# A change to a kernel

A Trainium2 kernel in raw Bass. Each change is traced through the code before it is run; then its result is given, and at the end why.

## The inputs

From the reference program:

~~~python
kernel_name = 'mk_flamingo_gated_d2_seqx_r4_7d18ed'
~~~

The reference program's inputs, by name, type and shape:

~~~text
x: float32 [4, 512, 256]
ctx_1024: float32 [4, 1024, 256]
mask_BxSxS2_ik0: int32 [4, 512, 1024]
g_xattn: float32 [2]
g_ffn: float32 [2]
L0_ffn_ln1_g: float32 [256]
L0_ffn_ln1_b: float32 [256]
L0_ffn_Wqkv: float32 [256, 768]
L0_ffn_Wproj: float32 [256, 256]
L0_ffn_ln2_g: float32 [256]
L0_ffn_ln2_b: float32 [256]
L0_ffn_Wgate: float32 [256, 8]
L0_ffn_W1: float32 [8, 256, 1024]
L0_ffn_b1: float32 [8, 1024]
L0_ffn_W2: float32 [8, 1024, 256]
L0_ffn_b2: float32 [8, 256]
L1_xattn_Wq: float32 [256, 256]
L1_xattn_Wk: float32 [256, 256]
L1_xattn_Wv: float32 [256, 256]
L1_xattn_Wo: float32 [256, 256]
L1_ffn_w_gate: float32 [704, 256]
L1_ffn_w_up: float32 [704, 256]
L1_ffn_w_down: float32 [256, 704]
~~~

## The kernel

This version passes the check below. Parts that the changes do not touch are left out, as marked.

~~~python
import numpy as np
# ... lines 2 to 8 stand in the diff
QT = S // P
KT = SK // P
NT = B * QT
DH = D // P
NBLK, RB = 32, 33
PADI = NBLK * RB
PITCH = RB + 1
SLOTS = S + NBLK
CH = 16
NCH = SLOTS // CH
ROW = SLOTS * PITCH
# ... lines 20 to 23 left out
    return bass.AP(tensor=t.tensor, offset=t.offset + offset, ap=dims)
# ... lines 25 to 33 left out
def layer_norm(nc, es, x_sb, out_sb, name):
# ... lines 35 to 38 left out
    stats_done = es.enter_context(nc.semaphore(f"{name}_stats_done"))
    var_done = es.enter_context(nc.semaphore(f"{name}_var_done"))
    std_done = es.enter_context(nc.semaphore(f"{name}_std_done"))
    rstd_done = es.enter_context(nc.semaphore(f"{name}_rstd_done"))
    with nc.Block() as block:
        @block.vector
        def _(dve):
            for t in range(NT):
                nc.vector.bn_stats(stats[:, t, :], x_sb[:, t, :]).then_inc(stats_done, 1)
# ... lines 48 to 51 left out
            nc.vector.tensor_scalar(std[:, :], mv[:, :, 1], EPS, None, ALU.add).then_inc(var_done, 1)
# ... lines 53 to 59 left out
        def _(act):
            act.wait_ge(var_done, NT + 1)
            nc.scalar.activation(std[:, :], std[:, :], ACT.Sqrt).then_inc(std_done, 1)
def transpose_tokens(nc, es, src, dst, ident, name, scale=None, bias=None, mul=1.0):
    ps = [es.enter_context(nc.psum_tensor(f"{name}_ps{i}", [P, 512], F32)) for i in range(2)]
    turned = es.enter_context(nc.semaphore(f"{name}_turned"))
    copied = es.enter_context(nc.semaphore(f"{name}_copied"))
    groups = src.shape[1] // 4
    with nc.Block() as block:
        @block.tensor
        def _(pe):
            for n in range(groups * DH):
# ... lines 72 to 74 left out
                for q in range(4):
                    last = nc.tensor.transpose(ps[n % 2][:, q * P:(q + 1) * P],
# ... lines 77 to 90 left out
def dtw_block(nc, d, x_sb, ident, ctxT):
    dist = nc.dram_tensor("dist", [P, ROW], F32).ap()
    path = nc.dram_tensor("path", [P, ROW], BF16).ap()
    with ExitStack() as es:
        xnT = es.enter_context(nc.sbuf_tensor("xnT", [P, DH, B * S], F32))
# ... lines 96 to 102 left out
def dtw_distances(nc, d, xnT, ctxT, dist):
    with ExitStack() as es:
        sq = es.enter_context(nc.sbuf_tensor("sq", [P, 2, 2, 512], F32))
        ones2 = es.enter_context(nc.sbuf_tensor("ones2", [P, 2, 2], F32))
        add2 = es.enter_context(nc.sbuf_tensor("add2", [2, 2], F32))
        rows_i = es.enter_context(nc.sbuf_tensor("rows_i", [2, B, PADI], F32))
        rows_j = es.enter_context(nc.sbuf_tensor("rows_j", [2, B, S], F32))
        stage = es.enter_context(nc.sbuf_tensor("stage", [P, SLOTS, PITCH], F32))
        ps_n = [es.enter_context(nc.psum_tensor(f"ps_n{i}", [P, 512], F32)) for i in range(2)]
# ... lines 112 to 120 left out
        stored = es.enter_context(nc.semaphore("d_stored"))
# ... lines 122 to 133 left out
            def _(sp):
                sp.dma_start(ones2[:], d["c_ones2"]).then_inc(consts, 16)
                sp.dma_start(add2[:], d["c_add2"]).then_inc(consts, 16)
            @block.gpsimd
            def _(pool):
                nc.gpsimd.memset(rows_i[:, :, :], 1.0).then_inc(filled, 1)
                pool.wait_ge(filled, 1)
                nc.gpsimd.memset(rows_i[0:1, :, SK:PADI], FAR2).then_inc(filled, 1)
                nc.gpsimd.memset(stage[:, S:SLOTS, :], FAR).then_inc(filled, 1)
                nc.gpsimd.memset(stage[:, 0:S, 0], FAR).then_inc(filled, 1)
# ... lines 144 to 181 left out
            def _(dve):
                for k in range(RB):
                    dve.wait_ge(prod, k + 1)
                    nc.vector.tensor_scalar(stage[:, 0:S, 1 + k], ps_d[k % 2][:, :], 0.0, None,
                                            ALU.max).then_inc(clipped, 1)
            @block.scalar
            def _(act):
                for k in range(RB):
                    act.wait_ge(clipped, k + 1)
                    nc.scalar.activation(stage[:, 0:S, 1 + k], stage[:, 0:S, 1 + k], ACT.Sqrt).then_inc(rooted, 1)
            @block.sync
            def _(sp):
                sp.wait_ge(rooted, RB)
                sp.dma_start(dist.rearrange("p (s k) -> p s k", k=PITCH), stage[:, :, :]).then_inc(stored, 16)
                sp.wait_ge(stored, 16)
def dtw_path(nc, d, dist, path):
    with ExitStack() as es:
        def sb(name, shape, dt):
            return es.enter_context(nc.sbuf_tensor(name, shape, dt))
        def sem(name):
            return es.enter_context(nc.semaphore(name))
# ... lines 203 to 209 left out
        up = [sb(f"up{i}", [P, CH, RB], BF16) for i in range(2)]
# ... lines 211 to 214 left out
        ruled, coded, kept = sem("ruled"), sem("coded"), sem("kept")
# ... lines 216 to 277 left out
    def sb(name, shape, dt):
        return es.enter_context(nc.sbuf_tensor(name, shape, dt))
    def sem(name):
        return es.enter_context(nc.semaphore(name))
    on = [sb(f"on{i}", [P, CH, PITCH], BF16) for i in range(2)]
    up = [sb(f"bup{i}", [P, CH + 1, PITCH], BF16) for i in range(2)]
# ... lines 284 to 306 left out
        def _(pool):
            nc.gpsimd.memset(code_all[:, SLOTS - 1:SLOTS + 1, :], 0.0).then_inc(b_end, 1)
            nc.gpsimd.memset(up_all[:, SLOTS - 1:SLOTS + 1, :], 0.0).then_inc(b_end, 1)
# ... lines 310 to 363 left out
        def sb(name, shape, dt):
            return es.enter_context(nc.sbuf_tensor(name, shape, dt))
        def sem(name):
            return es.enter_context(nc.semaphore(name))
        onp = sb("onp", [P, S, PITCH], BF16)
        rows = sb("ctx_rows", [P, RB, D], F32)
# ... lines 370 to 372 left out
        ps = [es.enter_context(nc.psum_tensor(f"ps_e{i}", [P, 512], F32)) for i in range(4)]
        got_path, got_rows, zeroed, split = sem("got_path"), sem("got_rows"), sem("zeroed"), sem("split")
        gated, summed, added = sem("gated"), sem("summed"), sem("e_added")
# ... lines 376 to 390 left out
            def _(pool):
                nc.gpsimd.memset(rows[:, :, :], 0.0).then_inc(zeroed, 1)
            @block.scalar
            def _(act):
                act.wait_ge(gated, 16)
                nc.scalar.activation(gate[:], gate[:], ACT.Tanh).then_inc(gated, 1)
# ... lines 397 to 442 left out
        self.nc, self.es, self.stage = nc, es, stage
        self.sems = []
    def sb(self, name, shape, dt=F32):
        return self.es.enter_context(self.nc.sbuf_tensor(f"{self.stage}_{name}", shape, dt))
    def ps(self, name, shape, dt=F32):
        return self.es.enter_context(self.nc.psum_tensor(f"{self.stage}_{name}", shape, dt))
    def sem(self, name):
        s = self.es.enter_context(self.nc.semaphore(f"{self.stage}_{name}"))
        self.sems.append(s)
        return s
    def clear(self):
        for s in self.sems:
            self.nc.gpsimd.sem_clear(s)
        self.nc.all_engine_barrier()
def project_tokens(nc, nm, jobs):
    ps = [nm.ps(f"proj{i}", [P, 512]) for i in range(2)]
    done, kept = nm.sem("proj_done"), [nm.sem("proj_kept0"), nm.sem("proj_kept1")]
# ... lines 460 to 472 left out
            def _(dve):
                for n, (out, lhs, rhs, view) in enumerate(jobs):
                    if n % 2 == 0:
                        dve.wait_ge(done, n + 1)
                        nc.vector.tensor_copy(out, view(ps[n % 2])).then_inc(kept[0], 1)
# ... lines 478 to 505 left out
        def _(pool):
            for n, (src, stk, slots, scale, rest) in enumerate(jobs):
                pool.wait_ge(second, n + 1)
                a, b = slots[1]
                nc.gpsimd.tensor_copy(stk[:, :, b * HD:(b + 1) * HD], stk[:, :, a * HD:(a + 1) * HD])
        @block.scalar
        def _(act):
            for n, (src, stk, slots, scale, rest) in enumerate(jobs):
                act.wait_ge(first, n + 1)
                a = slots[0][0]
                for b in slots[0][1:]:
                    nc.scalar.copy(stk[:, :, b * HD:(b + 1) * HD], stk[:, :, a * HD:(a + 1) * HD])
def turn_stacks(nc, nm, identb, jobs):
    ps = [nm.ps(f"turn{i}", [STK, 1024], BF16) for i in range(2)]
    turned, kept = nm.sem("turn_done"), [nm.sem("turn_kept0"), nm.sem("turn_kept1")]
    units = []
# ... lines 522 to 542 left out
        def _(dve):
            copies(dve, 0, nc.vector.tensor_copy)
        @block.scalar
        def _(act):
            copies(act, 1, nc.scalar.copy)
# ... lines 548 to 555 left out
    NE = 4
# ... lines 557 to 724 left out
def project_out(nc, nm, ident, attn, w, add):
    ps = [nm.ps(f"at{i}", [P, 512]) for i in range(2)]
    py = [nm.ps(f"ay{i}", [P, 512]) for i in range(2)]
    aT = nm.sb("attnT", [P, DH, QT * P])
    turned, kept, done, added = nm.sem("at_turned"), nm.sem("at_kept"), nm.sem("at_done"), nm.sem("at_added")
    with nc.Block() as block:
        @block.tensor
        def _(pe):
            for h in range(DH):
                for t in range(QT):
                    last = nc.tensor.transpose(ps[h][:, t * P:(t + 1) * P], attn[:, t, h * P:(h + 1) * P], ident[:, :])
                last.then_inc(turned, 1)
            pe.wait_ge(kept, DH)
            for t in range(QT):
                if t >= 2:
                    pe.wait_ge(added, t - 1)
                for h in range(DH):
                    last = nc.tensor.matmul(py[t % 2][:, 0:D], aT[:, h, t * P:(t + 1) * P], w[:, h, :],
# ... lines 743 to 745 left out
        def _(act):
            for h in range(DH):
                act.wait_ge(turned, h + 1)
                nc.scalar.copy(aT[:, h, :], ps[h][:, :]).then_inc(kept, 1)
        @block.vector
        def _(dve):
            for t in range(QT):
                dve.wait_ge(done, t + 1)
                add(t, py[t % 2][:, 0:D]).then_inc(added, 1)
def self_attention(nc, d, x_sb, y_sb, ident, identb):
    with ExitStack() as es:
        hT = es.enter_context(nc.sbuf_tensor("l0_hT", [P, DH, B * S], F32))
        vecs = es.enter_context(nc.sbuf_tensor("l0_vecs", [P, 2, DH], F32))
# ... lines 759 to 763 left out
        got = es.enter_context(nc.semaphore("l0_got"))
# ... lines 765 to 777 left out
        with ExitStack() as es1:
            layer_norm(nc, es1, x_sb, y_sb, "l0a")
            hn = es1.enter_context(nc.sbuf_tensor("l0_hn", [P, NT, D], F32))
# ... lines 781 to 783 left out
        sb = Names(nc, es, "l0")
# ... lines 785 to 792 left out
            def _(dve):
                nc.vector.memset(kT[STK:STK + MAXR, :, :], 1.0)
                nc.vector.memset(vt[:, :, :, HD:HD + 1], 1.0)
                nc.vector.memset(vt[:, :, :, HD + 1:VW], 0.0)
        with nc.Fori(0, B) as b:
# ... lines 798 to 804 left out
            with ExitStack() as e1:
# ... lines 806 to 810 left out
                rotated, summed = nm.sem("rotated"), nm.sem("rsummed")
                src = qkv[:, :, :].rearrange("p t (h c e) -> p (t h) c e", h=NH, c=3)
# ... lines 813 to 828 left out
                    def _(act):
                        nc.scalar.copy(vt[:, :, :, 0:HD].rearrange("p t h e -> p (t h) e"), src[:, :, 2, :])
# ... lines 831 to 835 left out
            with ExitStack() as e1:
                nm = Names(nc, e1, "l0a")
                attend(nc, nm, ident, identb, qT, kT, vt, attn, S, True,
                       lambda qt, f: tri_q[:, 512 - (qt + 1) * P:512], lambda kt: tri_k[:, :])
                nm.clear()
            with ExitStack() as e1:
                nm = Names(nc, e1, "l0o")
                def add(t, prod):
                    y = y_sb[:, bass.ds(b * QT + t, 1), :].rearrange("p o d -> p (o d)")
                    return nc.vector.tensor_tensor(y, prod, y, ALU.add)
                project_out(nc, nm, ident, attn, wproj, add)
                nm.clear()
# ... lines 848 to 878 stand in the diff
            @block.sync
            def _(sp):
# ... lines 881 to 892 stand in the diff
                                                wg[:, h, :], start=(h == 0), stop=(h == DH - 1))
                last.then_inc(scored, 1)
                pe.wait_ge(masked, 1)
                n = NT * NEXP
                nc.tensor.matmul(pc[:, 0:n], tri[:, :], mask[:, :, :].rearrange("p t e -> p (t e)"), start=True,
# ... lines 898 to 916 stand in the diff
                nc.scalar.activation(e[:, :, :], g[:, :, :], ACT.Exp).then_inc(exped, 1)
            @block.vector
            def _(dve):
                count = [0]
                def then(i):
                    count[0] += 1
                    i.then_inc(step, 1)
                    dve.wait_ge(step, count[0])
                tt, ts = nc.vector.tensor_tensor, nc.vector.tensor_scalar
                dve.wait_ge(scored, 1)
                lg = ps[:, 0:NT * NEXP].rearrange("p (t e) -> p t e", e=NEXP)
                then(nc.vector.tensor_reduce(m[:, :], lg, AX.X, ALU.max))
                tt(g[:, :, :], lg, per_token(m), ALU.subtract).then_inc(lowered, 1)
                dve.wait_ge(exped, 1)
                then(nc.vector.tensor_reduce(s[:, :], e[:, :, :], AX.X, ALU.add))
# ... lines 932 to 948 stand in the diff
                    if t < NT - 1:
                        then(i)
# ... lines 951 to 1044 stand in the diff
        gate = nm.sb("gate", [P, 2])
        got, gated = nm.sem("got"), nm.sem("gated")
        with nc.Block() as block:
            @block.sync
            def _(sp):
                sp.dma_start(gate[:], ap_of(d[name], 0, [[0, P], [1, 2]])).then_inc(got, 16)
            @block.scalar
            def _(act):
                act.wait_ge(got, 16)
                nc.scalar.activation(gate[:], gate[:], ACT.Tanh).then_inc(gated, 1)
            @block.vector
            def _(dve):
                dve.wait_ge(gated, 1)
# ... lines 1058 to 1068 stand in the diff
                def _(sp):
                    for i, n in enumerate(("L0_ffn_ln2_g", "L0_ffn_ln2_b")):
                        for h in range(DH):
                            sp.dma_start(vecs[:, i, h:h + 1],
                                         d[n][h * P:(h + 1) * P].rearrange("(p o) -> p o", o=1)).then_inc(got, 16)
                    sp.wait_ge(got, 64)
            hn = es1.enter_context(nc.sbuf_tensor("moe_hn", [P, NT, D], F32))
# ... lines 1076 to 1083 stand in the diff
        hT = es.enter_context(nc.sbuf_tensor("xa_hT", [P, DH, B * S], F32))
        w = {n: es.enter_context(nc.sbuf_tensor(f"xa_{n}", [P, DH, D], F32)) for n in ("wqT", "wkT", "wvT", "woT")}
        gate = es.enter_context(nc.sbuf_tensor("xa_gate", [P, 2], F32))
        got, gated = es.enter_context(nc.semaphore("xa_got")), es.enter_context(nc.semaphore("xa_gated"))
        with nc.Block() as block:
            @block.sync
            def _(sp):
                for n, t in w.items():
                    sp.dma_start(t[:], d[n].rearrange("(h p) n -> p h n", p=P)).then_inc(got, 16)
                sp.dma_start(gate[:], ap_of(d["g_xattn"], 0, [[0, P], [1, 2]])).then_inc(got, 16)
                sp.wait_ge(got, 80)
            @block.scalar
            def _(act):
                act.wait_ge(got, 80)
                nc.scalar.activation(gate[:], gate[:], ACT.Tanh)
# ... lines 1099 to 1102 left out
        sb = Names(nc, es, "xa")
# ... lines 1104 to 1111 left out
            def _(dve):
                nc.vector.memset(kT[STK:STK + MAXR, :, :], 1.0)
                nc.vector.memset(vt[:, :, :, HD:HD + 1], 1.0)
                nc.vector.memset(vt[:, :, :, HD + 1:VW], 0.0)
        with nc.Fori(0, B) as b:
            with ExitStack() as e0:
                mask = e0.enter_context(nc.sbuf_tensor("xa_mask", [P, QT, SK], I32))
                nm = Names(nc, e0, "xam")
                pm = [nm.ps(f"mt{i}", [P, 1024], BF16) for i in range(2)]
                mgot, biased, turned, kept = nm.sem("got"), nm.sem("biased"), nm.sem("turned"), nm.sem("kept")
                with nc.Block() as block:
                    @block.sync
                    def _(sp):
                        sp.dma_start(mask[:, :, :], d["mask_BxSxS2_ik0"][bass.ds(b, 1)].rearrange(
                            "o (t p) k -> p (o t) k", p=P)).then_inc(mgot, 16)
                    @block.vector
                    def _(dve):
                        dve.wait_ge(mgot, 16)
                        for t in range(QT):
                            nc.vector.tensor_scalar(bias_q[:, t, :], mask[:, t, :], 0.0, NEG, ALU.is_equal,
                                                    ALU.mult).then_inc(biased, 1)
                    @block.tensor
                    def _(pe):
                        pe.wait_ge(biased, QT)
                        for n in range(KT // 2):
                            if n >= 2:
                                pe.wait_ge(kept, n - 1)
                            for i in range(2):
                                for t in range(QT):
                                    kt = 2 * n + i
                                    last = nc.tensor.transpose(pm[n % 2][:, (i * QT + t) * P:(i * QT + t + 1) * P],
# ... lines 1143 to 1145 left out
                    def _(act):
                        for n in range(KT // 2):
                            act.wait_ge(turned, n + 1)
                            nc.scalar.copy(bias_k[:, 2 * n:2 * n + 2, :],
                                           pm[n % 2][:, :].rearrange("p (i s) -> p i s", i=2)).then_inc(kept, 1)
# ... lines 1151 to 1215 left out
    signed, absed, step, graded, done = nm.sem("signed"), nm.sem("absed"), nm.sem("step"), nm.sem("graded"), nm.sem("done")
# ... lines 1217 to 1226 left out
            def then(i):
                count[0] += 1
                i.then_inc(step, 1)
                dve.wait_ge(step, count[0])
# ... lines 1231 to 1288 left out
    ps = [nm.ps(f"tr{i}", [P, 512]) for i in range(4)]
    turned, kept = nm.sem("tr_turned"), [nm.sem("tr_kept0"), nm.sem("tr_kept1")]
    with nc.Block() as block:
        @block.tensor
        def _(pe):
            for n, (src, dst) in enumerate(jobs):
                r, c = src.shape
                if n >= 4:
                    pe.wait_ge(kept[n % 2], (n - 4) // 2 + 1)
                nc.tensor.transpose(ps[n % 4][0:c, 0:r], src, ident[0:r, 0:r]).then_inc(turned, 1)
# ... lines 1299 to 1305 left out
        def _(dve):
            copies(dve, 0, nc.vector.tensor_copy)
        @block.scalar
        def _(act):
            copies(act, 1, nc.scalar.copy)
def fp4_ffn(nc, d, x_sb, ident):
    with ExitStack() as es:
# ... lines 1313 to 1318 left out
            wr = nm.sb("rows", [P, 2, FPAD, D])
            wq = nm.sb("rowsq", [P, 2, FPAD, D])
            dr = nm.sb("down", [P, DH, FI])
            dq = nm.sb("downq", [P, DH, FI])
            got = nm.sem("got")
# ... lines 1324 to 1336 left out
                def _(act):
                    act.wait_ge(got, 96)
                    nc.scalar.activation(gate[:], gate[:], ACT.Tanh)
# ... lines 1340 to 1368 left out
        with nc.Fori(0, B) as b, ExitStack() as e0:
            hid = e0.enter_context(nc.sbuf_tensor("ff_hid", [P, QT, FI], F32))
            hq = e0.enter_context(nc.sbuf_tensor("ff_hq", [P, QT, FI], F32))
            with ExitStack() as e1:
# ... lines 1373 to 1380 left out
                with nc.Block() as block:
                    @block.tensor
                    def _(pe):
                        pe.wait_ge(static, 1)
                        for n, (t, f) in enumerate(units):
                            if n >= 4:
                                pe.wait_ge(mixed, n - 3)
                            for i, ps in enumerate((pg, pu)):
                                for h in range(DH):
                                    last = nc.tensor.matmul(ps[n % 4][:, 0:HALF], xb[:, h, t * P:(t + 1) * P],
# ... lines 1391 to 1414 left out
            with ExitStack() as e1:
                nm = Names(nc, e1, "ffd")
                hqT = nm.sb("hqT", [P, 2, FPAD, P])
                pt = [nm.ps(f"t{i}", [P, 1024]) for i in range(2)]
                py = [nm.ps(f"y{i}", [P, 512]) for i in range(2)]
                turned, kept, down, added = nm.sem("turned"), nm.sem("kept"), nm.sem("down"), nm.sem("added")
                last_rows = FI - (FPAD - 1) * P
                with nc.Block() as block:
                    @block.tensor
                    def _(pe):
                        def turn(t):
                            if t >= 2:
                                pe.wait_ge(kept, 2 * (t - 1))
                            for c in range(FPAD):
                                r = P if c < FPAD - 1 else last_rows
                                last = nc.tensor.transpose(pt[t % 2][0:r, c * P:(c + 1) * P], hq[:, t, c * P:c * P + r],
                                                           ident[:, :])
                            last.then_inc(turned, 1)
                        def product(t):
# ... lines 1434 to 1436 left out
                            for c in range(FPAD):
                                r = P if c < FPAD - 1 else last_rows
                                last = nc.tensor.matmul(py[t % 2][:, 0:D], hqT[0:r, t % 2, c, :], wd[0:r, c, :],
# ... lines 1440 to 1447 left out
                    def _(act):
                        for t in range(QT):
                            act.wait_ge(turned, t + 1)
                            if t >= 2:
                                act.wait_ge(down, t - 1)
                            n = FPAD - 1
                            nc.scalar.copy(hqT[:, t % 2, 0:n, :],
                                           pt[t % 2][:, 0:n * P].rearrange("p (c s) -> p c s", s=P)).then_inc(kept, 1)
                            nc.scalar.copy(hqT[0:last_rows, t % 2, n, :],
                                           pt[t % 2][0:last_rows, n * P:(n + 1) * P]).then_inc(kept, 1)
                    @block.vector
                    def _(dve):
                        for t in range(QT):
                            dve.wait_ge(down, t + 1)
                            x = x_sb[:, bass.ds(b * QT + t, 1), :].rearrange("p o d -> p (o d)")
                            nc.vector.scalar_tensor_tensor(x, py[t % 2][:, 0:D], gate[:, 1:2], x, ALU.mult,
                                                           ALU.add).then_inc(added, 1)
# ... lines 1465 to 1475 left out
def constants():
# ... lines 1477 to 1492 left out
    c["c_identb"] = bf16_bits(np.eye(P, dtype=np.float32))
    inv = 1.0 / 10000.0 ** (np.arange(0, HD, 2, dtype=np.float32) / np.float32(HD))
    ang = np.arange(S, dtype=np.float32)[:, None] * inv.astype(np.float32)
    tab = np.stack([np.sin(ang), np.cos(ang)]).astype(np.float32)
    tab = tab.reshape(2, QT, P, 1, HD // 2).transpose(2, 0, 1, 3, 4)
    c["c_rope"] = np.ascontiguousarray(np.broadcast_to(tab, (P, 2, QT, NH, HD // 2)).reshape(P, 2, QT * NH, HD // 2))
    tri = np.where(np.arange(P)[None, :] <= np.arange(P)[:, None], 0, NEG).astype(np.float32)
    c["c_tri_q"] = bf16_bits(np.concatenate([np.zeros((P, 512 - P), np.float32), tri], 1))
# ... lines 1501 to 1506 stand in the diff
    with ExitStack() as es:
        ctx_nat = es.enter_context(nc.sbuf_tensor("ctx_nat", [P, B * KT, D], F32))
        came = es.enter_context(nc.semaphore("inputs_came"))
        with nc.Block() as block:
            @block.sync
            def _(sp):
                sp.dma_start(x_sb[:], x_src.rearrange("b (t p) d -> p (b t) d", p=P)).then_inc(came, 16)
                sp.dma_start(ident[:], d["c_ident"]).then_inc(came, 16)
                sp.dma_start(identb[:], d["c_identb"].bitcast(BF16)).then_inc(came, 16)
                sp.wait_ge(came, 64)
            @block.scalar
            def _(act):
                act.dma_start(ctx_nat[:], d["ctx_1024"].rearrange("b (t p) d -> p (b t) d", p=P)).then_inc(came, 16)
            @block.gpsimd
            def _(pool):
                nc.gpsimd.memset(ctxT[:, :, :, SK:PADI], 0.0)
        transpose_tokens(nc, es, ctx_nat, lambda g, h: ctxT[:, g // 2, h, (g % 2) * 512:(g % 2) * 512 + 512],
                         ident, "cT")
def build(nc, d, out, phases=("dtw", "l0", "xa", "ffn")):
    with ExitStack() as es:
        x_sb = es.enter_context(nc.sbuf_tensor("x_sb", [P, NT, D], F32))
        ident = es.enter_context(nc.sbuf_tensor("ident", [P, P], F32))
        identb = es.enter_context(nc.sbuf_tensor("identb", [P, P], BF16))
        ctxT = es.enter_context(nc.sbuf_tensor("ctxT", [P, B, DH, PADI], F32))
        load_all(nc, d, x_sb, ident, identb, ctxT, d["x"])
        clear_released(nc)
        if "dtw" in phases:
            dtw_block(nc, d, x_sb, ident, ctxT)
            clear_released(nc)
        if "l0" in phases:
            with ExitStack() as es1:
                y_sb = es1.enter_context(nc.sbuf_tensor("y_sb", [P, NT, D], F32))
                self_attention(nc, d, x_sb, y_sb, ident, identb)
                clear_released(nc)
                moe(nc, d, x_sb, y_sb, ident)
                clear_released(nc)
        if "xa" in phases:
            cross_attention(nc, d, x_sb, ident, identb, ctxT)
            clear_released(nc)
        if "ffn" in phases:
            fp4_ffn(nc, d, x_sb, ident)
            clear_released(nc)
        stored = es.enter_context(nc.semaphore("out_stored"))
        with nc.Block() as block:
            @block.sync
            def _(sp):
                sp.dma_start(out.rearrange("b (t p) d -> p (b t) d", p=P), x_sb[:]).then_inc(stored, 16)
                sp.wait_ge(stored, 16)
# ... lines 1555 to 1570 left out
~~~

## The check

Each version is built for the chip and then run in the instruction-level simulator with its race detector on. The run must end, and the outputs must be finite and agree with the reference within bounds. A version can fail by a data race, a semaphore race, a deadlock, NaN or inf, wrong values, a read of memory that it has not written, or a refusal by the build. The simulator fills memory that was never written with NaN and refuses most reads of bytes that still belong to an earlier tile. The race detector takes semaphore waits and drains, with what follows from them, as order. Queue order serves between TensorE's matmuls and transposes, except in the row-tile case below; on another engine it does not order a compute instruction's write after an earlier compute instruction's read, whatever the distance. It also counts as data races, when nothing orders them, two engines on one PSUM bank and 32-partition quadrant, reads included; two matmuls from different row tiles of one tiling mode into one bank and quadrant; and two Pool instructions in which different Q7 cores both read or both write the same 16 partitions, the cores being counted from each operand's start partition. A wait on an engine's compute instruction covers its earlier compute instructions. Most reads of SBUF or PSUM bytes last written under another tensor's name are refused, padding included.

## Change 1, to the kernel above

~~~diff
--- before.py
+++ after.py
@@ -2,7 +2,7 @@
 import concourse.bass as bass
 from concourse import mybir
 from contextlib import ExitStack
-F32, BF16, I32, I8 = mybir.dt.float32, mybir.dt.bfloat16, mybir.dt.int32, mybir.dt.int8
+F32, BF16, I32, U32, I8 = mybir.dt.float32, mybir.dt.bfloat16, mybir.dt.int32, mybir.dt.uint32, mybir.dt.int8
 ALU, ACT, AX = mybir.AluOpType, mybir.ActivationFunctionType, mybir.AxisListType
 P = 128
 B, S, D, SK = 4, 512, 256, 1024
@@ -848,31 +848,32 @@
 NEXP, FF = 8, 4 * D
 CAP = -(-2 * B * S // NEXP)
 FC = FF // P
-def route(nc, es, d, y_sb, h2T, gatew):
+FULL = 1 << 16
+def route(nc, d, h2T, hn, xs, slots, gates):
     with ExitStack() as es1:
         nm = Names(nc, es1, "rt")
         wg = nm.sb("wg", [P, DH, NEXP])
         tri = nm.sb("tri", [P, P])
         ones = nm.sb("ones", [P, P])
-        ident = nm.sb("ident", [P, P])
         rank = nm.sb("rank", [P, NT, NEXP])
-        b2 = nm.sb("b2", [NEXP, D])
+        base = nm.sb("base", [P, NT, NEXP])
+        zeros = nm.sb("zeros", [P, 8, D])
         g = nm.sb("g", [P, NT, NEXP])
         e = nm.sb("e", [P, NT, NEXP])
         eq = nm.sb("eq", [P, NT, NEXP])
-        hot = [nm.sb(f"hot{i}", [P, NT, NEXP]) for i in range(2)]
+        hot = nm.sb("hot", [P, 2, NT, NEXP])
         mask = nm.sb("mask", [P, NT, NEXP])
         before = nm.sb("before", [P, NT, NEXP])
+        val = nm.sb("val", [P, 3, NT, NEXP])
+        pick = nm.sb("pick", [P, 2, 3, NT, NEXP])
+        got_f = nm.sb("slotf", [P, 2, 2, NT])
         m = nm.sb("m", [P, NT])
         s = nm.sb("s", [P, NT])
-        gwT = nm.sb("gwT", [NEXP, NT * P])
         ps = nm.ps("lg", [P, 512])
         pc = nm.ps("cum", [P, 512])
-        pt = [nm.ps(f"gT{i}", [NEXP, 512]) for i in range(2)]
-        pb = [nm.ps(f"gb{i}", [P, 512]) for i in range(2)]
         got, scored, lowered, exped = nm.sem("got"), nm.sem("scored"), nm.sem("lowered"), nm.sem("exped")
-        step, masked, counted, weighted = nm.sem("step"), nm.sem("masked"), nm.sem("counted"), nm.sem("weighted")
-        turned, kept, biased, added = nm.sem("turned"), nm.sem("kept"), nm.sem("biased"), nm.sem("added")
+        step, masked, counted, indexed = nm.sem("step"), nm.sem("masked"), nm.sem("counted"), nm.sem("indexed")
+        zeroed, cleared, sent = nm.sem("zeroed"), nm.sem("cleared"), nm.sem("sent")
         def per_token(t):
             return ap_of(t[:, :], 0, [t[:, :].ap[0], [1, NT], [0, NEXP]])
         with nc.Block() as block:
@@ -881,12 +882,26 @@
                 sp.dma_start(wg[:], d["L0_ffn_Wgate"].rearrange("(h p) n -> p h n", p=P)).then_inc(got, 16)
                 sp.dma_start(tri[:], d["c_tri"]).then_inc(got, 16)
                 sp.dma_start(ones[:], d["c_ones"]).then_inc(got, 16)
-                sp.dma_start(ident[:], d["c_ident"]).then_inc(got, 16)
                 sp.dma_start(rank[:], d["c_rank"]).then_inc(got, 16)
-                sp.dma_start(b2[:], d["L0_ffn_b2"]).then_inc(got, 16)
+                sp.dma_start(base[:], d["c_base"]).then_inc(got, 16)
+                sp.wait_ge(zeroed, 1)
+                for q in range(NEXP * CAP // (8 * P)):
+                    sp.dma_start(xs[q * 8 * P:(q + 1) * 8 * P, :].rearrange("(p r) k -> p r k", p=P),
+                                 zeros[:, :, :]).then_inc(cleared, 16)
+            @block.gpsimd
+            def _(pool):
+                nc.gpsimd.memset(zeros[:, :, :], 0.0).then_inc(zeroed, 1)
+                pool.wait_ge(cleared, 16 * (NEXP * CAP // (8 * P)))
+                pool.wait_ge(indexed, 1)
+                for t in range(NT):
+                    for c in range(2):
+                        nc.gpsimd.indirect_dma_start(
+                            xs[:, :], bass.IndirectOffsetOnAxis(slots[:, c, 0, t:t + 1], 0), hn[:, t, :], None,
+                            bounds_check=NEXP * CAP - 1, oob_is_err=False).then_inc(sent, 16)
+                pool.wait_ge(sent, 16 * 2 * NT)
             @block.tensor
             def _(pe):
-                pe.wait_ge(got, 96)
+                pe.wait_ge(got, 80)
                 for t in range(NT):
                     for h in range(DH):
                         last = nc.tensor.matmul(ps[:, t * NEXP:(t + 1) * NEXP], h2T[:, h, t * P:(t + 1) * P],
@@ -898,19 +913,6 @@
                                  stop=False)
                 nc.tensor.matmul(pc[:, 0:n], ones[:, :], before[:, :, :].rearrange("p t e -> p (t e)"), start=False,
                                  stop=True).then_inc(counted, 1)
-                pe.wait_ge(weighted, 1)
-                for q in range(NT // 4):
-                    if q >= 2:
-                        pe.wait_ge(kept, q - 1)
-                    for i in range(4):
-                        last = nc.tensor.transpose(pt[q % 2][:, i * P:(i + 1) * P], gatew[:, 4 * q + i, :], ident[:, :])
-                    last.then_inc(turned, 1)
-                for t in range(NT):
-                    pe.wait_ge(kept, t // 4 + 1)
-                    if t >= 2:
-                        pe.wait_ge(added, t - 1)
-                    nc.tensor.matmul(pb[t % 2][:, 0:D], gwT[:, t * P:(t + 1) * P], b2[:, :], start=True,
-                                     stop=True).then_inc(biased, 1)
             @block.scalar
             def _(act):
                 act.wait_ge(lowered, 1)
@@ -932,17 +934,17 @@
                 then(nc.vector.reciprocal(s[:, :], s[:, :]))
                 then(tt(g[:, :, :], e[:, :, :], per_token(s), ALU.mult))
                 then(nc.vector.tensor_copy(e[:, :, :], g[:, :, :]))
-                dve.wait_ge(got, 96)
+                dve.wait_ge(got, 80)
                 for i in range(2):
                     then(nc.vector.tensor_reduce(m[:, :], e[:, :, :], AX.X, ALU.max))
                     then(tt(eq[:, :, :], e[:, :, :], per_token(m), ALU.is_equal))
                     then(tt(eq[:, :, :], eq[:, :, :], rank[:, :, :], ALU.mult))
                     then(nc.vector.tensor_reduce(m[:, :], eq[:, :, :], AX.X, ALU.max))
-                    then(tt(hot[i][:, :, :], eq[:, :, :], per_token(m), ALU.is_equal))
+                    then(tt(hot[:, i, :, :], eq[:, :, :], per_token(m), ALU.is_equal))
                     if i == 0:
-                        then(nc.vector.scalar_tensor_tensor(e[:, :, :], hot[0][:, :, :], -2.0, e[:, :, :], ALU.mult,
+                        then(nc.vector.scalar_tensor_tensor(e[:, :, :], hot[:, 0, :, :], -2.0, e[:, :, :], ALU.mult,
                                                             ALU.add))
-                then(tt(mask[:, :, :], hot[0][:, :, :], hot[1][:, :, :], ALU.add))
+                then(tt(mask[:, :, :], hot[:, 0, :, :], hot[:, 1, :, :], ALU.add))
                 then(nc.vector.memset(before[:, 0, :], 0.0))
                 for t in range(1, NT):
                     i = tt(before[:, t, :], before[:, t - 1, :], mask[:, t - 1, :], ALU.add)
@@ -951,94 +953,184 @@
                 i.then_inc(masked, 1)
                 dve.wait_ge(counted, 1)
                 cum = pc[:, 0:NT * NEXP].rearrange("p (t e) -> p t e", e=NEXP)
-                then(ts(eq[:, :, :], cum, float(CAP), None, ALU.is_le))
-                then(tt(mask[:, :, :], mask[:, :, :], eq[:, :, :], ALU.mult))
-                tt(gatew[:, :, :], g[:, :, :], mask[:, :, :], ALU.mult).then_inc(weighted, 1)
-                for q in range(NT // 4):
-                    dve.wait_ge(turned, q + 1)
-                    nc.vector.tensor_copy(gwT[:, q * 512:(q + 1) * 512], pt[q % 2][:, :]).then_inc(kept, 1)
-                for t in range(NT):
-                    dve.wait_ge(biased, t + 1)
-                    tt(y_sb[:, t, :], pb[t % 2][:, 0:D], y_sb[:, t, :], ALU.add).then_inc(added, 1)
-def experts(nc, d, y_sb, h2T, gatew):
+                ts(val[:, 0, :, :], cum, float(CAP), float(FULL), ALU.is_gt, ALU.mult)
+                ts(val[:, 1, :, :], cum, float(CAP), None, ALU.min)
+                then(ts(val[:, 2, :, :], cum, float(CAP), None, ALU.is_le))
+                then(tt(val[:, 0, :, :], val[:, 0, :, :], cum, ALU.add))
+                tt(val[:, 2, :, :], val[:, 2, :, :], g[:, :, :], ALU.mult)
+                tt(val[:, 0, :, :], val[:, 0, :, :], base[:, :, :], ALU.add)
+                then(tt(val[:, 1, :, :], val[:, 1, :, :], base[:, :, :], ALU.add))
+                for c in range(2):
+                    for v in range(3):
+                        i = tt(pick[:, c, v, :, :], val[:, v, :, :], hot[:, c, :, :], ALU.mult)
+                then(i)
+                for c in range(2):
+                    for v in range(2):
+                        i = nc.vector.tensor_reduce(got_f[:, c, v, :], pick[:, c, v, :, :], AX.X, ALU.add)
+                    nc.vector.tensor_reduce(gates[:, c, :], pick[:, c, 2, :, :], AX.X, ALU.add)
+                then(i)
+                nc.vector.tensor_copy(slots[:, :, :, :], got_f[:, :, :, :]).then_inc(indexed, 1)
+        nm.clear()
+def experts(nc, d, y_sb, ident, vecs, xs, ys, slots, gates):
+    NE = 4
+    ST = CAP // P
     with ExitStack() as es:
         nm = Names(nc, es, "ex")
-        w1 = [nm.sb(f"w1_{i}", [P, DH, FF]) for i in range(2)]
-        w2 = [nm.sb(f"w2_{i}", [P, FC, D]) for i in range(2)]
-        b1 = [nm.sb(f"b1_{i}", [P, FC]) for i in range(2)]
-        hm = [nm.sb(f"hm{i}", [P, FC, 512]) for i in range(2)]
-        pu = [nm.ps(f"up{i}", [P, 512]) for i in range(4)]
+        w1 = [nm.sb(f"w1_{i}", [P, DH, FF]) for i in range(NE)]
+        w2 = [nm.sb(f"w2_{i}", [P, FC, D]) for i in range(NE)]
+        b1 = [nm.sb(f"b1_{i}", [P, FC]) for i in range(NE)]
+        b2 = [nm.sb(f"b2_{i}", [P, D]) for i in range(NE)]
+        xr = [nm.sb(f"xr{i}", [P, ST, D]) for i in range(2)]
+        xT = [nm.sb(f"xT{i}", [P, DH, CAP]) for i in range(2)]
+        hm = [nm.sb(f"hm{i}", [P, FC, CAP]) for i in range(2)]
+        yr = nm.sb("yr", [P, 2, ST, D])
+        pt = [nm.ps(f"t{i}", [P, CAP]) for i in range(2)]
+        pu = [nm.ps(f"up{i}", [P, CAP]) for i in range(4)]
         pd = [nm.ps(f"dn{i}", [P, 512]) for i in range(2)]
-        got = [nm.sem("got0"), nm.sem("got1")]
-        up, act_done, down, added = nm.sem("up"), nm.sem("act"), nm.sem("down"), nm.sem("added")
-        units = [(i, tb) for i in range(2) for tb in range(B)]
-        with nc.Fori(0, NEXP // 2) as pair:
+        got = [nm.sem(f"got{i}") for i in range(NE)]
+        rows = [nm.sem(f"rows{i}") for i in range(2)]
+        turned, kept = nm.sem("turned"), nm.sem("kept")
+        up, gelued, down, summed = nm.sem("up"), nm.sem("gelued"), nm.sem("down"), nm.sem("summed")
+        stored = [nm.sem(f"stored{i}") for i in range(2)]
+        with nc.Fori(0, NEXP // NE) as turn:
             with nc.Block() as block:
                 @block.sync
                 def _(sp):
-                    for i in range(2):
-                        ex = pair * 2 + i
+                    def load_rows(i):
+                        if i >= 2:
+                            sp.wait_ge(turned, DH * (i - 1))
+                        sp.dma_start(xr[i % 2][:, :, :], xs[bass.ds((turn * NE + i) * CAP, CAP), :].rearrange(
+                            "(t p) k -> p t k", p=P)).then_inc(rows[i % 2], 16)
+                    load_rows(0)
+                    for i in range(NE):
+                        ex = turn * NE + i
                         sp.dma_start(w1[i][:, :, :], d["L0_ffn_W1"][bass.ds(ex, 1)].rearrange(
                             "o (h p) n -> p (o h) n", p=P)).then_inc(got[i], 16)
                         sp.dma_start(b1[i][:, :], d["b1_epc"][bass.ds(ex, 1)].rearrange(
-                            "o p c -> p (o c)")).then_inc(got[i], 16)
-                        sp.dma_start(w2[i][:, :, :], d["L0_ffn_W2"][bass.ds(ex, 1)].rearrange(
+                            "o p c -> p (o c)", p=P)).then_inc(got[i], 16)
+                        if i == 0:
+                            load_rows(1)
+                    for i in range(2, NE):
+                        load_rows(i)
+                @block.scalar
+                def _(act):
+                    for i in range(NE):
+                        ex = turn * NE + i
+                        act.dma_start(w2[i][:, :, :], d["L0_ffn_W2"][bass.ds(ex, 1)].rearrange(
                             "o (c p) n -> p (o c) n", p=P)).then_inc(got[i], 16)
+                        src = d["L0_ffn_b2"][bass.ds(ex, 1), :].rearrange("o n -> (o n)").partition_broadcast(P)
+                        act.dma_start(b2[i][:, :], src).then_inc(got[i], 16)
+                    for i in range(NE):
+                        act.wait_ge(got[i], 64)
+                        if i >= 2:
+                            act.wait_ge(down, (i - 1) * ST)
+                        for c in range(FC):
+                            k = i * FC + c
+                            act.wait_ge(up, k + 1)
+                            nc.scalar.activation(hm[i % 2][:, c, :], pu[k % 4][:, :], ACT.Gelu,
+                                                 bias=b1[i][:, c:c + 1]).then_inc(gelued, 1)
+                @block.gpsimd
+                def _(pool):
+                    for i in range(NE):
+                        pool.wait_ge(summed, (i + 1) * ST)
+                        pool.dma_start(ys[bass.ds((turn * NE + i) * CAP, CAP), :].rearrange("(t p) k -> p t k", p=P),
+                                       yr[:, i % 2, :, :]).then_inc(stored[i % 2], 16)
+                    for i in range(2):
+                        pool.wait_ge(stored[i], 16 * NE // 2)
                 @block.tensor
                 def _(pe):
-                    def ups(n):
-                        i, tb = units[n]
-                        if tb == 0:
-                            pe.wait_ge(got[i], 48)
+                    def turns(i):
+                        pe.wait_ge(rows[i % 2], 16 * (i // 2 + 1))
+                        for h in range(DH):
+                            if i >= 1:
+                                pe.wait_ge(kept, DH * (i - 1) + h + 1)
+                            for t in range(ST):
+                                last = nc.tensor.transpose(pt[h][:, t * P:(t + 1) * P],
+                                                           xr[i % 2][:, t, h * P:(h + 1) * P], ident[:, :])
+                            last.then_inc(turned, 1)
+                    def ups(i):
+                        pe.wait_ge(kept, DH * (i + 1))
+                        pe.wait_ge(got[i], 64)
                         for c in range(FC):
-                            k = n * FC + c
+                            k = i * FC + c
                             if k >= 4:
-                                pe.wait_ge(act_done, k - 3)
+                                pe.wait_ge(gelued, k - 3)
                             for h in range(DH):
                                 last = nc.tensor.matmul(pu[k % 4][:, :], w1[i][:, h, c * P:(c + 1) * P],
-                                                        h2T[:, h, tb * 512:(tb + 1) * 512], start=(h == 0),
-                                                        stop=(h == DH - 1))
+                                                        xT[i % 2][:, h, :], start=(h == 0), stop=(h == DH - 1))
                             last.then_inc(up, 1)
-                    def downs(n):
-                        i, tb = units[n]
-                        pe.wait_ge(act_done, (n + 1) * FC)
-                        for q in range(4):
-                            k = n * 4 + q
+                    def downs(i):
+                        pe.wait_ge(gelued, (i + 1) * FC)
+                        for t in range(ST):
+                            k = i * ST + t
                             if k >= 2:
-                                pe.wait_ge(added, k - 1)
+                                pe.wait_ge(summed, k - 1)
                             for c in range(FC):
-                                last = nc.tensor.matmul(pd[k % 2][:, 0:D], hm[n % 2][:, c, q * P:(q + 1) * P],
+                                last = nc.tensor.matmul(pd[k % 2][:, 0:D], hm[i % 2][:, c, t * P:(t + 1) * P],
                                                         w2[i][:, c, :], start=(c == 0), stop=(c == FC - 1))
                             last.then_inc(down, 1)
-                    ups(0)
-                    for n in range(1, len(units)):
-                        ups(n)
-                        downs(n - 1)
-                    downs(len(units) - 1)
-                @block.scalar
-                def _(act):
-                    for n, (i, tb) in enumerate(units):
-                        if tb == 0:
-                            act.wait_ge(got[i], 48)
-                        if n >= 2:
-                            act.wait_ge(down, (n - 1) * 4)
-                        for c in range(FC):
-                            k = n * FC + c
-                            act.wait_ge(up, k + 1)
-                            nc.scalar.activation(hm[n % 2][:, c, :], pu[k % 4][:, :], ACT.Gelu,
-                                                 bias=b1[i][:, c:c + 1]).then_inc(act_done, 1)
+                    turns(0)
+                    for i in range(NE):
+                        ups(i)
+                        if i + 1 < NE:
+                            turns(i + 1)
+                        if i:
+                            downs(i - 1)
+                    downs(NE - 1)
                 @block.vector
                 def _(dve):
-                    for n, (i, tb) in enumerate(units):
-                        for q in range(4):
-                            k, t = n * 4 + q, tb * 4 + q
+                    def keep(i):
+                        for h in range(DH):
+                            dve.wait_ge(turned, DH * i + h + 1)
+                            if i >= 2:
+                                dve.wait_ge(up, (i - 1) * FC)
+                            nc.vector.tensor_scalar(xT[i % 2][:, h, :], pt[h][:, :], vecs[:, 0, h:h + 1],
+                                                    vecs[:, 1, h:h + 1], ALU.mult, ALU.add).then_inc(kept, 1)
+                    def sums(i):
+                        for t in range(ST):
+                            k = i * ST + t
                             dve.wait_ge(down, k + 1)
-                            if n >= 4:
-                                dve.wait_ge(added, k - 15)
-                            gs = gatew[:, t, bass.ds(pair * 2 + i, 1)]
-                            nc.vector.scalar_tensor_tensor(y_sb[:, t, :], pd[k % 2][:, 0:D], gs, y_sb[:, t, :],
-                                                           ALU.mult, ALU.add).then_inc(added, 1)
+                            if i >= 2 and t == 0:
+                                dve.wait_ge(stored[i % 2], 16 * (i // 2))
+                            nc.vector.tensor_tensor(yr[:, i % 2, t, :], pd[k % 2][:, 0:D], b2[i][:, :],
+                                                    ALU.add).then_inc(summed, 1)
+                    dve.wait_ge(got[0], 64)
+                    keep(0)
+                    for i in range(NE):
+                        if i + 1 < NE:
+                            keep(i + 1)
+                        if i:
+                            sums(i - 1)
+                    for j in range(1, NE):
+                        dve.wait_ge(got[j], 64)
+                    sums(NE - 1)
             nm.clear()
+    with ExitStack() as es:
+        nm = Names(nc, es, "gb")
+        NR = 8
+        back = nm.sb("back", [P, NR, D])
+        came = [nm.sem(f"came{i}") for i in range(NR)]
+        added = nm.sem("added")
+        units = [(t, c) for c in range(2) for t in range(NT)]
+        with nc.Block() as block:
+            @block.gpsimd
+            def _(pool):
+                for n, (t, c) in enumerate(units):
+                    if n >= NR:
+                        pool.wait_ge(added, n - NR + 1)
+                    nc.gpsimd.indirect_dma_start(back[:, n % NR, :], None, ys[:, :],
+                                                 bass.IndirectOffsetOnAxis(slots[:, c, 1, t:t + 1], 0),
+                                                 bounds_check=NEXP * CAP - 1,
+                                                 oob_is_err=False).then_inc(came[n % NR], 16)
+            @block.vector
+            def _(dve):
+                for n, (t, c) in enumerate(units):
+                    dve.wait_ge(came[n % NR], 16 * (n // NR + 1))
+                    if n >= NT:
+                        dve.wait_ge(added, n - NT + 1)
+                    nc.vector.scalar_tensor_tensor(y_sb[:, t, :], back[:, n % NR, :], gates[:, c, t:t + 1],
+                                                   y_sb[:, t, :], ALU.mult, ALU.add).then_inc(added, 1)
+        nm.clear()
 def gated_add(nc, d, name, layer, x_sb, y_sb):
     with ExitStack() as es:
         nm = Names(nc, es, f"ga_{name}{layer}")
@@ -1058,11 +1150,14 @@
                 nc.vector.scalar_tensor_tensor(x_sb[:, :, :], y_sb[:, :, :], gate[:, layer:layer + 1], x_sb[:, :, :],
                                                ALU.mult, ALU.add)
 def moe(nc, d, x_sb, y_sb, ident):
+    xs = nc.dram_tensor("expert_in", [NEXP * CAP, D], F32).ap()
+    ys = nc.dram_tensor("expert_out", [NEXP * CAP, D], F32).ap()
     with ExitStack() as es:
-        h2T = es.enter_context(nc.sbuf_tensor("moe_hT", [P, DH, B * S], F32))
-        gatew = es.enter_context(nc.sbuf_tensor("moe_gate", [P, NT, NEXP], F32))
+        slots = es.enter_context(nc.sbuf_tensor("moe_slots", [P, 2, 2, NT], U32))
+        gates = es.enter_context(nc.sbuf_tensor("moe_gates", [P, 2, NT], F32))
+        vecs = es.enter_context(nc.sbuf_tensor("moe_vecs", [P, 2, DH], F32))
         with ExitStack() as es1:
-            vecs = es1.enter_context(nc.sbuf_tensor("moe_vecs", [P, 2, DH], F32))
+            h2T = es1.enter_context(nc.sbuf_tensor("moe_hT", [P, DH, B * S], F32))
             got = es1.enter_context(nc.semaphore("moe_got"))
             with nc.Block() as block:
                 @block.sync
@@ -1076,8 +1171,8 @@
             layer_norm(nc, es1, y_sb, hn, "lnm")
             transpose_tokens(nc, es1, hn, lambda g, h: h2T[:, h, g * 512:(g + 1) * 512], ident, "mT",
                              scale=vecs[:, 0, :], bias=vecs[:, 1, :])
-        route(nc, es, d, y_sb, h2T, gatew)
-        experts(nc, d, y_sb, h2T, gatew)
+            route(nc, d, h2T, hn, xs, slots, gates)
+        experts(nc, d, y_sb, ident, vecs, xs, ys, slots, gates)
     gated_add(nc, d, "g_ffn", 0, x_sb, y_sb)
 def cross_attention(nc, d, x_sb, ident, identb, ctxT):
     with ExitStack() as es:
@@ -1501,6 +1596,7 @@
     c["c_tri_k"] = bf16_bits(tri.T)
     c["c_tri"] = np.ascontiguousarray(np.tri(P, dtype=np.float32).T)
     c["c_ones"] = np.ones((P, P), np.float32)
+    c["c_base"] = np.ascontiguousarray(np.broadcast_to(np.arange(NEXP, dtype=np.float32) * CAP - 1, (P, NT, NEXP)))
     c["c_rank"] = np.ascontiguousarray(np.broadcast_to(np.arange(NEXP, 0, -1, dtype=np.float32), (P, NT, NEXP)))
     return c
 def load_all(nc, d, x_sb, ident, identb, ctxT, x_src):
~~~

### Trace

1. Hunks in order.
- Header: adds `U32`.
- `route`: drops the b2 product (`gwT`, `pt`, `pb`, `ident`). Adds `base`, `zeros`, `val`, `pick`, `got_f`, semaphores `indexed`, `zeroed`, `cleared`, `sent`; `got` goes from 96 to 80; Pool scatters `hn` rows into DRAM `xs`.
- `route` vector tail: computes `slots` (U32) and `gates`, then `nm.clear()`.
- `experts`: four experts per trip of a two-trip loop; rows gathered from `xs`, turned, multiplied, stored to `ys`; then a "gb" stage gathers `ys` into `back` and adds to `y_sb`.
- `moe`: DRAM `xs`, `ys`; `slots`, `gates`, `vecs` in the outer stack; `h2T`, `hn` live through `route`.
- `constants`: `c_base`.

2. `route` loads: `wg`, `tri`, `ones`, `rank`, `base` give 5 x 16 = 80, the full total that PE and DVE await. Every wait left on `weighted`, `turned`, `kept`, `biased` or `added` went with its block, so none is orphaned. `c_base` is [128, 16, 8], the shape of `base`.

3. Clearing `xs`. CAP = 2*4*512/8 = 512, so `xs` has 4096 rows. `NEXP * CAP // (8 * P)` is 4; each DMA covers 1024 rows as [128, 8, 256], the shape of `zeros`. SP waits `zeroed` 1; Pool waits `cleared` 64, the full sum of four DMAs, so no partial count can pass it. The clear is finished before any scatter.

4. Slot arithmetic. `c_tri` is the transpose of a lower triangle, so the product with `mask` is an inclusive count; `before` times `ones` adds earlier tiles. A kept token has cum 1..512, and base is 512e - 1, giving 512e..512e+511. For a dropped one, `val[:, 0]` adds 65536, above 4095, so `oob_is_err=False` applies. The largest value, 65536 + 2048 + 3583, is exact in fp32. `val[:, 1]` uses min(cum, 512), always in 0..4095 for the chosen expert. `hot` is one-hot because `rank` entries are distinct and positive, so the sum over experts picks one value.

5. Do the vector steps lack waits? `val` 0, 1 and 2 are written in turn and the third is under `then`, which covers the earlier two. The add of `cum` to `val[:, 0]` is waited for before `base` is added. The gate product and both base adds end in a `then`. All six `pick` writes precede `then(i)`. In the reduction loop `i` is `got_f[:, 1, 1]`; the `gates[:, 1]` reduction is after it and uncovered. The copy to `slots` needs only `got_f`, so that read is covered. `gates` is next read in "gb" after DVE waits `came[0]`, which a Pool DMA posts after Pool waited `summed` from later DVE instructions; those cover the `gates` write.
Each arithmetic instruction reads at most one PSUM tensor, `cum`.

6. Do the 32 scatters race with each other? No wait stands between them. Each covers 128 tokens; kept (token, choice) pairs have distinct slots, since the two choices name different experts and cum counts each expert's tokens once. Dropped rows write nothing. The rows are disjoint in fact; the Trainium skill asks unique indices within one DMA, which holds. How the detector represents an indirect destination is not shown, so a residual doubt stays. Pool awaits `sent` 512 = 16*2*16 before the block ends.

7. Space in `route`: small beside what follows. PSUM there: two banks from `transpose_tokens`, still open in `es1`, plus `lg` and `cum`, four of eight.
In `experts`, KiB per partition: w1 32, w2 32, b2 4, xr 8, xT 8, hm 32, yr 8, about 124; outside it `x_sb` 16, `y_sb` 16, `ctxT` 33, identities 0.75. About 190 against roughly 208. PSUM: pt 2 + pu 4 + pd 2 = 8 banks, exactly full, with `route`'s already released.

8. `experts` order on PE: turns0, ups0, turns1, ups1, turns2, downs0, ups2, turns3, downs1, ups3, downs2, downs3. DVE: keep0, keep1, keep2, sums0, keep3, sums1, sums2, sums3. Is there a cycle?
- turns1 waits `kept` 1 and 2 from keep0; ups1 waits 4 from keep1.
- turns2 waits `rows[0]` 32; SP issues that load at `turned` 2. keep2 waits `turned` 5, 6 and `up` 8, all earlier on PE.
- downs0 at k = 2 waits `summed` 1; sums0 follows keep2, whose inputs precede downs0.
- ACT for i = 2 waits `down` 4, and downs0 precedes ups2; for i = 3, `down` 8 and downs1 precedes ups3. In ups2 the `gelued` wait at k = 20 is 17, i = 2's first activation, met.
- sums2 waits `stored[0]` 16; Pool stores expert 0 after `summed` 4. No cycle.

9. Buffers reused. `xr[0]` is reloaded after `turned` 2, so turns0 has read it. `xT[0]` is rewritten by keep2 after `up` 8. `pt[h]` is rewritten after its `kept`. `hm[0]` is rewritten after `down` 4. `pd[k % 2]` is rewritten after `summed` k - 1. `pu[k % 4]` waits `gelued` k - 3. Each `pt`, `pu`, `pd` is its own bank, so PE never shares a bank with a reader. The four fp32 transposes per bank do not accumulate, so bit clearing does no harm.

10. Is `b2[1]` read before it landed? DVE waits only `got[0]` before sums1. But sums1 waits `down` 5, from downs1, and PE waited `got[1]` 64 in ups1 earlier. The ordering follows through PE; likewise for `b2[2]`. `got[i]` collects four DMAs from two queues and is awaited only at 64.
`rows[0]` and `stored[0]` each take a second DMA only after the first's waiter passed: reload needs `turned`, and the second store needs `summed` 12, after DVE's wait on `stored[0]`. No semaphore race appears.

11. Values. `hn` is scattered without scale and bias; keep applies `vecs` 0 and 1 per partition of the turned rows, matching `h2T`. Empty rows are zeros, become bias, and stay finite. `ys` is stored over all 4096 rows, so every gather reads written data; a dropped choice multiplies a finite row by gate 0. Adding `b2` before gating equals the removed gate-times-b2 product.

12. "gb": n >= 8 waits `added` n - 7 before reusing a `back` slot, and `came[n % 8]` is awaited at 16*(n//8 + 1), one DMA in flight per semaphore. At n = 16, `added` 1 guards the second update of `y_sb[:, 0]`; at n = 31, `added` 16. All indices are in bounds, so `back` is fully written under its own name. Pool awaited both `stored` totals before the loop's clear and barrier, so `ys` has landed.

13. Operands: indirect DMAs are on Pool, where they belong; offsets are [128, 1] U32 in SBUF; no Pool instruction touches PSUM; vector operands all start at partition 0. `vecs` now outlives `es1`, as keep needs.

14. No fault was found. The riskiest access is the set of unsynchronised scatters into `xs`; unique slots and `pool.wait_ge(sent, 16 * 2 * NT)` close it, save for a detector that would count whole destinations. The forecast is a pass.

Verdict before the run: it passes the check (chance of passing: 82 in 100).

### Result

The version failed with a semaphore race.

~~~text
SemaphoreRace: Pool (I-6415) drains, which waits for semaphore $218 ex_stored0 to reach 64, the software DGE's count for the DMAs it queued on it, but the semaphore is at 32 after being decremented or cleared without a dma_reset: on hardware Pool is still waiting (dma_reset the semaphore before clearing it).
~~~

## Trying a fix

Pool drains for `ex_stored0` to reach 64, the software DGE's own count, but the semaphore stands at 32. In `experts`, experts 0 and 2 each store `yr` with `pool.dma_start` and increment `stored[0]` by 16, so 32 per trip. `nc.Fori(0, NEXP // NE)` makes two trips. `nm.clear()` zeroes the semaphore after trip one, while the DGE's count stays; trip two brings 32 against 64. The Pool store inside the cleared loop, added by the change, set it off; `stored[1]` has the same slip. A repair must reset that count or keep Pool's DMAs off a semaphore cleared inside a loop. Issuing the stores and their final waits from SP needs no reset, like `rows` and `got`. `sent` and `came` are used in no such loop and stay.

~~~diff
--- before.py
+++ after.py
@@ -1013,4 +1013,10 @@
                     for i in range(2, NE):
                         load_rows(i)
+                    for i in range(NE):
+                        sp.wait_ge(summed, (i + 1) * ST)
+                        sp.dma_start(ys[bass.ds((turn * NE + i) * CAP, CAP), :].rearrange("(t p) k -> p t k", p=P),
+                                     yr[:, i % 2, :, :]).then_inc(stored[i % 2], 16)
+                    for i in range(2):
+                        sp.wait_ge(stored[i], 16 * NE // 2)
                 @block.scalar
                 def _(act):
@@ -1030,12 +1036,4 @@
                             nc.scalar.activation(hm[i % 2][:, c, :], pu[k % 4][:, :], ACT.Gelu,
                                                  bias=b1[i][:, c:c + 1]).then_inc(gelued, 1)
-                @block.gpsimd
-                def _(pool):
-                    for i in range(NE):
-                        pool.wait_ge(summed, (i + 1) * ST)
-                        pool.dma_start(ys[bass.ds((turn * NE + i) * CAP, CAP), :].rearrange("(t p) k -> p t k", p=P),
-                                       yr[:, i % 2, :, :]).then_inc(stored[i % 2], 16)
-                    for i in range(2):
-                        pool.wait_ge(stored[i], 16 * NE // 2)
                 @block.tensor
                 def _(pe):
~~~

No software DGE count remains on either `stored` semaphore, so the clear is harmless. SP has issued every row load before it first waits on `summed`; those loads need only `turned` 2 and 4, which precede the stores, so no cycle arises. SP's final waits keep `ys` complete before the gather. The remaining risk is a second fault in the "gb" stage, which the first run had not reached, or a `came` semaphore sharing a number with an earlier Pool DMA's; both seem less likely than a pass. Chance of passing: 80 in 100.

The patched version passed the check.

The run confirms that moving the four stores and their final waits to SP cures the fault, with the same counts and order for `yr` and `ys`; the patched version was not run on a chip. Given up is the stores' place on Pool's own queue: they now follow SP's loads. `sent` and `came` still take Pool's DMAs and are cleared by `nm.clear()` without a reset, once each; mend them before either is put in a loop.

## Why change 1 failed

The deciding rule is the message's own: a semaphore on which the software DGE has queued DMAs needs a `dma_reset` before it is cleared, where Pool's DMAs increment it again after the clear. Before the change the same `clear()` was harmless in `experts`, because every DMA on its semaphores was issued from SP, as were the other DMAs on `Names` semaphores in the printed parts of the kernel before the change. The message says that Pool would still be waiting on hardware; that harm was not tried on a chip.

The trace in hindsight. Step 10 went wrong: "No semaphore race appears." It tested `stored` only within one trip, for two DMAs sharing a count. Step 12 did name "the loop's clear and barrier", and its conclusion that `ys` has landed is true, but it did not ask what the clear does to the semaphore.

The printed code showed the pattern: `pool.dma_start(...)` with `.then_inc(stored[i % 2], 16)`, a name made by `nm.sem`, and `sem_clear` in a two-trip loop. Step 2 checked the semaphore waits that were removed, but no step asked which DGE fills each cleared semaphore. Step 6's account of `sent` likewise stopped at the wait; `sent` is cleared too, though only once, and the patched version passes with it so. Step 3's `cleared` is filled from SP, so it has no software DGE count.

The doubt in step 6 about the scatters did not decide the case: the patched version keeps them. Step 14 was wrong to find no fault.

To carry over. When a change moves DMAs to Pool's queue, check whether their completion semaphores are cleared afterwards, above all in a loop, and compare the software DGE's running total with the value after the clear.
